# A change to a kernel

A Trainium2 kernel in raw Bass. Each change is traced through the code before it is run; then its result is given, and at the end why.

## The kernel

This version passes the check below. Parts that the changes do not touch are left out, as marked.

~~~python
from contextlib import ExitStack
import numpy as np
import concourse.bass as bass
from concourse import mybir
F32 = mybir.dt.float32
F32R = mybir.dt.float32r
I32 = mybir.dt.int32
ALU = mybir.AluOpType
ACT = mybir.ActivationFunctionType
AX = mybir.AxisListType
P = 128
B, N, C = 8, 256, 128
NC_ = 512
HEADS, D = 16, 8
QT = N // P
# ... lines 16 to 18 left out
TILES = B * QT
G = 4
T = HEADS // G
QUADS = B * T
ROWS = 32
SCALE = float(D) ** -0.5
EPS = 1e-5
E, I = 8, 512
IC = I // P
BANK = 512
def wait_for(engine, sem, value):
    if not isinstance(value, int) or value > 0:
        engine.wait_ge(sem, value)
def layernorm(vec, act, src, dst, stats, aggr, rstd, done):
# ... lines 33 to 43 left out
    def vector_norm(i, first=False):
# ... lines 45 to 48 left out
        vec.tensor_scalar(dst[:, i, :], src[:, i, :], aggr[:, i, 0:1], rstd[:, 1, i:i + 1],
                          ALU.subtract, ALU.mult).then_inc(norm_out, 1)
    return vector_stats, scalar_std, vector_norm
XUNITS = 2 * KT
# ... lines 53 to 55 left out
RING = 3
EARLY = TILES - QT
PAIR = G // 2
# ... lines 59 to 66 stand in the diff
        sb = lambda name, shape, dt=F32: ctx.enter_context(nc.sbuf_tensor(name, shape, dt))
        psum = lambda name, banks=1: ctx.enter_context(nc.psum_tensor(name, [P, banks * BANK], F32))
# ... lines 69 to 74 left out
        conf_filled, conf_copied = sem("conf_filled"), sem("conf_copied")
# ... lines 76 to 81 stand in the diff
        xt_filled, xt_copied = sem("xt_filled"), sem("xt_copied")
# ... lines 83 to 98 left out
        xn, xnT = sb("xn", [P, TILES, C]), sb("xnT", [P, N])
# ... lines 100 to 117 left out
        places_ps = logits_ps[:, BANK // 2:BANK // 2 + EARLY * E]
# ... lines 119 to 233 left out
        def _(pool):
# ... lines 235 to 260 left out
            def norm_rows(c):
                rows = slice(QT * c, QT * (c + 1))
                pool.wait_ge(m.aggr_in, QT * (c + 1))
                pool.tensor_scalar(m.var[:, rows], m.aggr[:, rows, 1], EPS, None, ALU.add).then_inc(var_in, 1)
                pool.wait_ge(var_in, c + 1)
                pool.tensor_tensor(m.rstd[:, 1, rows], m.var[:, rows], m.minus_half[:].to_broadcast([P, QT]), ALU.pow)\
                    .then_inc(rstd2_in, 1)
                pool.wait_ge(rstd2_in, c + 1)
                for t in range(QT * c, QT * (c + 1)):
                    pool.tensor_scalar(m.h[:, t, :], m.x[:, t, :], m.aggr[:, t, 0:1], m.rstd[:, 1, t:t + 1],
                                       ALU.subtract, ALU.mult).then_inc(m.norm_out, 1)
# ... lines 272 to 288 left out
            pool.tensor_copy(ident_r[:], m.ident[:]).then_inc(ident_done, 1)
# ... lines 290 to 294 left out
                fill_values(q)
# ... lines 296 to 303 stand in the diff
                    all_max = rowmax[:, par].rearrange("p (a g) q -> p a g q", a=2)
# ... lines 305 to 309 left out
                    pool.tensor_copy(slots[:, :, 0], all_max).then_inc(split_max, 1)
                    pool.wait_ge(split_max, 2 * q + 1)
                    pool.tensor_tensor(slots[:, :, 1], all_max, slots[:, :, 0], ALU.subtract).then_inc(split_max, 1)
# ... lines 313 to 315 left out
                if r == 3 and b == -1:
                    split_own(1)
                    add_bias(0)
# ... lines 319 to 324 stand in the diff
                    pool.affine_select(out=m.earlier[:], in_=m.earlier[:], compare_op=ALU.is_gt, fill=0.0, base=0,
                                       pattern=[[1, E], [-1, E]], channel_multiplier=0).then_inc(m.earlier_ready, 1)
                if s == 4:
                    iota = lambda out, pattern, base, per_partition: pool.iota(
                        out, pattern=pattern, base=base, channel_multiplier=per_partition,
                        allow_small_or_imprecise_dtypes=True).then_inc(m.consts, 1)
                    pool.memset(before[:], 1.0).then_inc(before_one, 1)
# ... lines 332 to 337 stand in the diff
                    pool.affine_select(out=before[:], in_=before[:], compare_op=ALU.is_gt, fill=0.0, base=0,
                                       pattern=[[1, P]], channel_multiplier=-1).then_inc(before_done, 1)
                    pool.wait_ge(before_done, 1)
                    pool.tensor_copy(m.before_r[:], before[:]).then_inc(m.consts, 1)
# ... lines 342 to 350 left out
        def _(act):
# ... lines 352 to 355 left out
            def copy_xT(c):
                act.wait_ge(xt_filled, c + 1)
                wait_for(act, v_filled, c)
                act.activation(xnT[:], bank("xT", c)[:, 0:N], ACT.Copy).then_inc(xt_copied, 1)
# ... lines 360 to 387 left out
            copy_xT(1)
            deviation(FIRST, TILES, 2)
            act.activation(warm[:, 1:2], m.eps[:], ACT.Exp)
# ... lines 391 to 397 stand in the diff
                        if 1 <= s <= QUADS:
                            act.wait_ge(pv_filled, s)
                            wait_for(act, out_filled, s - 1)
                            act.activation(pv_sb[:], pv_ps[:, 0:N], ACT.Copy).then_inc(pv_copied, 1)
# ... lines 402 to 428 left out
        def _(vec):
# ... lines 430 to 459 left out
            def normalize(q):
# ... lines 461 to 463 left out
                vec.reciprocal(rsum[:, par], quad_out[:, :, :, D:D + 1]).then_inc(rsum_ready, 1)
                vec.wait_ge(rsum_ready, q + 1)
                if t == 0:
                    wait_for(vec, attnT_filled, q // T)
# ... lines 468 to 476 stand in the diff
                    vec.tensor_copy(m.conf_all[:], conf_ps.rearrange("p (k e) -> p k e", e=E)).then_inc(conf_copied, 1)
# ... lines 478 to 524 stand in the diff
                    vec.bn_stats(m.stats[:, i, :], m.x[:, i, :]).then_inc(m.stats_in, 1)
# ... lines 526 to 553 left out
            def step(s, b, r):
                for w in range(MUNITS):
                    if has_scores(s + 2):
                        reduce_unit(s + 2, w)
                    if w == 1 and r == 1 and b >= 1:
# ... lines 559 to 561 left out
                        vec.tensor_tensor(tiles, bank("proj", b - 1)[:, 0:QT * C].rearrange("p (q c) -> p q c", c=C), tiles,
                                          ALU.add)\
                           .then_inc(proj_done, 1)
# ... lines 565 to 581 stand in the diff
                                      m.conf_all[:, 0].unsqueeze(1).to_broadcast([P, EARLY, E]), ALU.add).then_inc(m.z_done, 1)
                if has_scores(s + 2):
                    row_maxima(s + 2)
            steps(step)
        @block.tensor
        def _(pe):
            def transpose_x(c):
                pe.wait_ge(norm_out, QT * (c + 1))
                ps = free_bank(pe, "xT", c)
                for q in range(QT):
                    mm = pe.transpose(ps[:, q * P:(q + 1) * P], xn[:, QT * c + q, :], m.ident[:])
                mm.then_inc(xt_filled, 1)
            def project_keys_queries(c):
                pe.wait_ge(xt_copied, c + 1)
                ps = free_bank(pe, "kq", c)
                pe.matmul(ps[:, 0:N], wqkv[:, C:2 * C], xnT[:], start=True, stop=True)
                pe.matmul(ps[:, N:2 * N], wqkv[:, 0:C], xnT[:], start=True, stop=True).then_inc(kq_filled, 1)
            def project_values(c):
                ps = free_bank(pe, "v", c)
                for q in range(QT):
                    mm = pe.matmul(ps[:, q * C:(q + 1) * C], xnT[:, q * P:(q + 1) * P], wqkv[:, 2 * C:3 * C],
                                   start=True, stop=True)
                mm.then_inc(v_filled, 1)
            def max_half(q, w, a):
# ... lines 606 to 610 left out
                if w < G:
                    g, i = divmod(w, QT)
                    mm = pe.matmul(max_ps[w % 2][:, a * BANK:(a + 1) * BANK], blocks[rows, t, g, i * P:(i + 1) * P],
                                   keys[rows, t, 0:NC_], start=True, stop=True)
                else:
                    for i in range(QT):
                        first = a * BANK + i * N
                        mm = pe.matmul(max_ps[w % 2][:, first:first + N], blocks[rows, t, w - G, i * P:(i + 1) * P],
# ... lines 619 to 646 left out
            def transpose_out(q):
                pe.wait_ge(pv_copied, q + 1)
                ps = free_bank(pe, "out", q)
                for i in range(QT):
                    mm = pe.transpose(ps[:, i * P:(i + 1) * P], pv_sb[:, i * P:(i + 1) * P], m.ident[:])
                mm.then_inc(out_filled, 1)
            def transpose_attention(b):
                pe.wait_ge(out_done, T * (b + 1))
                ps = free_bank(pe, "attnT", b)
                for i in range(QT):
                    mm = pe.transpose(ps[:, i * P:(i + 1) * P], attn[:, i, :], m.ident[:])
                mm.then_inc(attnT_filled, 1)
            def project_out(b):
                pe.wait_ge(attnT_copied, b + 1)
                ps = free_bank(pe, "proj", b)
                for i in range(QT):
                    mm = pe.matmul(ps[:, i * C:(i + 1) * C], attnT[:, i, :], wproj[:], start=True, stop=True)
# ... lines 664 to 667 left out
            def early_rows(k):
                if k == 0:
                    pe.wait_ge(max_done, QUADS * MUNITS)
                    pe.wait_ge(half_const, 2)
                    pe.wait_ge(m.router_in, 48)
                    pe.matmul(conf_ps, m.ones[0:1, :], m.conf_rows[0:1, :], start=True, stop=True).then_inc(conf_filled, 1)
                if 1 <= k <= 4:
                    pe.wait_ge(rows_copied, k)
                    for t in range(4 * k - 4, min(4 * k, EARLY)):
                        mm = pe.matmul(logits_ps[:, t * E:(t + 1) * E], m.hT[:, t % 4 * P:(t % 4 + 1) * P], m.conf_w[:],
                                       start=True, stop=True)
                    if k == 4:
                        mm.then_inc(z_filled, 1)
                if k < 4:
                    pe.wait_ge(m.norm_out, min(4 * k + 4, EARLY))
# ... lines 683 to 695 stand in the diff
            pe.wait_ge(ident_done, 1)
# ... lines 697 to 708 left out
            def step(s, b, r):
                for i in range(GROUPS):
# ... lines 711 to 717 left out
                    if i == 1:
# ... lines 719 to 723 left out
                        if s == QUADS + 1:
# ... lines 725 to 746 stand in the diff
                        if r == 1 and 0 <= b < B - 2:
                            transpose_x(b + 2)
                        if r == 2 and b + 2 < B:
                            project_values(b + 2)
            steps(step)
class Memory:
    def __init__(self, nc, ctx):
        sb = lambda name, shape, dt=F32: ctx.enter_context(nc.sbuf_tensor(name, shape, dt))
        self.x = sb("x", [P, TILES, C])
        self.gate, self.up = sb("gate", [P, E, I]), sb("up", [P, E, I])
        self.ones = sb("ones", [P, P])
        self.eps = sb("eps_sb", [P, 1])
        self.ident = sb("ident", [P, P])
        sem = lambda name: ctx.enter_context(nc.semaphore(name))
        self.gate_up_in = sem("gate_up_in")
# ... lines 762 to 764 left out
        self.conf_w, self.conf_rows, self.conf_all = sb("conf_w", [P, E]), sb("conf_rows", [1, 2 * E]), sb("conf_all", [P, 2, E])
        self.hT, self.z = sb("hT", [P, 4 * P]), sb("z", [P, TILES, E])
        self.bids, self.pair, self.rank = sb("bids", [P, TILES, E]), sb("pair", [P, TILES, E, E]), sb("rank", [P, TILES, E])
# ... lines 768 to 774 stand in the diff
        self.consts, self.picks_ready, self.rows_ready = sem("route_consts"), sem("picks_ready"), sem("rows_ready")
        self.z_done, self.pairs_done, self.earlier_ready = sem("z_done"), sem("pairs_done"), sem("earlier_ready")
# ... lines 777 to 782 left out
SLOTS = (2 * TILES * P + E * (P - 1)) // P
SLOTS_PAD = -(-SLOTS // 4) * 4
PICKS = 2 * TILES * P
# ... lines 786 to 792 stand in the diff
def experts(nc, m, d, out):
    with ExitStack() as ctx:
        sem = lambda name: ctx.enter_context(nc.semaphore(name))
        sb = lambda name, shape, dt=F32: ctx.enter_context(nc.sbuf_tensor(name, shape, dt))
        psum = lambda name: ctx.enter_context(nc.psum_tensor(name, [P, BANK], F32))
# ... lines 798 to 801 left out
        gap_ready, weights_done = sem("gap_ready"), sem("weights_done")
        route = sem("route")
# ... lines 804 to 810 stand in the diff
        y_loaded = [sem(f"y_loaded{i}") for i in range(2 * CHUNKS)]
        x_loaded = [sem(f"x_loaded{i}") for i in range(4)]
        y_stored = [sem(f"y_stored{i}") for i in range(4)]
# ... lines 814 to 820 stand in the diff
        h_dram = nc.dram_tensor("h_rows", (TILES * P, C), F32, kind="Internal").ap()
        outs_dram = nc.dram_tensor("pick_outs", (PICKS + SLOTS_PAD * P, C), F32, kind="Internal").ap()
        down = sb("down", [P, E, IC, C])
# ... lines 824 to 841 left out
        gap, weight = sb("gap", [P, 2, TILES, 1]), sb("weight", [P, 2, TILES, 1])
        picked = sb("bid_picked", [P, 2, TILES, E])
        full = sb("full", [P, E, TILES])
        tiles_of, first, end = sb("tiles_of", [P, E]), sb("first_slot", [P, E]), sb("end_slot", [P, E])
        before_e = sb("before_e", [P, E, E])
        ended, slot_e = sb("ended", [1, SLOTS_PAD, E]), sb("slot_e", [1, SLOTS_PAD])
# ... lines 848 to 860 stand in the diff
        block = ctx.enter_context(nc.Block())
        def slots(step, last):
            for j in range(last):
                step(*divmod(j, 4))
        def exists(i, r, shift):
            return 0 <= 4 * i + r + shift < SLOTS
        def hot_lane(engine, i, k, t):
            return engine.tensor_scalar(lane_hot[:, i, :], m.lane_index[:], lane[:, k, t:t + 1], m.pick_id[:, k, t:t + 1],
                                        ALU.is_equal, ALU.mult)
        def hot_chunk(engine, i, k, t):
            return engine.tensor_scalar(chunk_hot[:, i, :], m.lane_index[:], chunk[:, k, t:t + 1], None, ALU.is_equal)
# ... lines 872 to 888 left out
        def _(pool):
            iota = lambda out, pattern, base, per_partition: pool.iota(
# ... lines 891 to 896 left out
            iota(spare_id[:], [[P, SLOTS_PAD]], PICKS + 1, 1)
            pool.wait_ge(const_start, 1)
            pool.affine_select(out=chunk_mask[:], in_=chunk_mask[:], compare_op=ALU.is_ge, fill=0.0, base=-TILES,
                               pattern=[[-TILES, E]], channel_multiplier=1).then_inc(const_ready, 1)
# ... lines 901 to 906 stand in the diff
                if j >= 4:
                    pool.wait_ge(xT_filled, j - 3)
                pool.indirect_dma_start(x_in[:, j % 4, :], None, h_dram,
                                        bass.IndirectOffsetOnAxis(ap=source[:, j:j + 1], axis=0))\
                    .then_inc(x_loaded[j % 4], 16)
            def store(j):
                if j == 0:
                    pool.wait_ge(sources_ready, 2)
                pool.wait_ge(y_copied, j + 1)
                pool.indirect_dma_start(outs_dram, bass.IndirectOffsetOnAxis(ap=target[:, j:j + 1], axis=0),
                                        y_out[:, j % 4, :], None).then_inc(y_stored[j % 4], 16)
# ... lines 918 to 925 left out
        def _(act):
# ... lines 927 to 929 left out
            def hot_chunks(a):
# ... lines 931 to 935 left out
                act.activation(chunk_hot[:, a * BATCH:(a + 1) * BATCH, :], distance[:, a], ACT.Relu, scale=-1.0,
                               bias=m.ones[:, 0:1]).then_inc(act_chunk, 1)
            act.wait_ge(chunks_ready, 2)
            hot_chunks(0)
# ... lines 940 to 966 stand in the diff
                    act.activation(y_in[:, 1, t, :], y_in[:, 1, t, :], ACT.Copy, scale=weight[:, 1, t, :]).then_inc(second_weighted, 1)
# ... lines 968 to 977 left out
            act.wait_ge(stored, 16 * CHUNKS)
# ... lines 979 to 992 stand in the diff
            vec.wait_ge(m.rows_ready, 7)
            vec.tensor_copy(chunk[early], chunk_i[early]).then_inc(chunks_ready, 1)
            vec.tensor_copy(lane[early], lane_i[early]).then_inc(chunks_ready, 1)
            vec.wait_ge(chunks_ready, 2)
# ... lines 997 to 1006 stand in the diff
            steps = [0]
            def then(op):
# ... lines 1009 to 1020 stand in the diff
            then(vec.tensor_tensor(pair, pair, late_higher[:], ALU.add))
            then(vec.tensor_reduce(m.rank[:, EARLY:], pair, axis=AX.X, op=ALU.add))
            late_top, late_place = m.top[:, :, EARLY:], m.place[:, EARLY:]
            vec.tensor_scalar(m.picks[:, EARLY:TILES, :], m.rank[:, EARLY:], 1.5, None, ALU.is_lt).then_inc(m.picks_ready, 1)
# ... lines 1025 to 1031 stand in the diff
            counts = t_ps[0][:, QT * E:(QT + 1) * E]
            vec.tensor_tensor(late_place, t_ps[0][:, 0:QT * E].rearrange("p (t e) -> p t e", e=E),
                              m.expert_rows[:].unsqueeze(1).to_broadcast([P, QT, E]), ALU.add)
# ... lines 1035 to 1040 left out
            vec.tensor_copy(m.row[late], m.row_f[late])
            then(vec.tensor_reduce(chunk_slot[:], chunk_tiles[:], axis=AX.X, op=ALU.add))
            vec.tensor_scalar(chunk_i[late], m.row[late], P.bit_length() - 1, None, ALU.logical_shift_right)
# ... lines 1044 to 1052 stand in the diff
            vec.tensor_scalar(slot_hot[:], slot_of[:], chunk_slot[:], None, ALU.is_equal).then_inc(slot_hot_ready, 1)
            then(vec.tensor_tensor(before_e[:], m.earlier[:], tiles_of[:].unsqueeze(1).to_broadcast([P, E, E]), ALU.mult))
            vec.wait_ge(map_filled, 1)
            vec.tensor_copy(chunk_map[:], gate_ps[0][:, 0:P]).then_inc(map_copied, 1)
# ... lines 1057 to 1062 left out
            vec.tensor_scalar(source[:], token[:], -1.0, 0.0, ALU.add, ALU.max).then_inc(sources_ready, 1)
# ... lines 1064 to 1069 left out
            vec.scalar_tensor_tensor(target[:], spare[:], -1.0, found[:], ALU.add, ALU.add).then_inc(sources_ready, 1)
# ... lines 1071 to 1074 left out
            for k in range(2):
                vec.tensor_tensor(gap[:, k], best[:, k], best[:, 1 - k], ALU.subtract).then_inc(gap_ready, 1)
            def copy_xT(j, r):
                vec.wait_ge(xT_filled, j + 1)
                wait_for(vec, up_filled, j - 1)
# ... lines 1080 to 1100 stand in the diff
                for t in range(c * CHUNK, (c + 1) * CHUNK):
                    vec.scalar_tensor_tensor(m.x[:, t, :], y_in[:, 0, t, :], weight[:, 0, t, :], m.x[:, t, :],
                                             ALU.mult, ALU.add).then_inc(first_added, 1)
# ... lines 1104 to 1106 left out
                vec.tensor_tensor(rows, rows, y_in[:, 1, c * CHUNK:(c + 1) * CHUNK, :], ALU.add).then_inc(summed, 1)
        @block.tensor
# ... lines 1109 to 1115 stand in the diff
                mm = pe.transpose(t_ps[0][:, i * P:(i + 1) * P], m.h[:, EARLY + i, :], m.ident[:])
            mm.then_inc(ht_filled, 1)
            idle(1)
            pe.wait_ge(ht_copied, 1)
            for i in range(QT):
                mm = pe.matmul(up_ps[1][:, i * E:(i + 1) * E], m.hT[:, i * P:(i + 1) * P], m.conf_w[:], start=True, stop=True)
            mm.then_inc(logits_filled, 1)
            counts = t_ps[0][:, 0:(QT + 1) * E]
            pe.wait_ge(m.consts, CONSTS)
            for t in range(EARLY):
                pe.matmul(counts, m.ones_r[:], m.picks[:, t, :].unsqueeze(1).to_broadcast([P, QT + 1, E]),
# ... lines 1127 to 1139 stand in the diff
            pe.matmul(counts, m.before_r[:], m.picks[:, EARLY:, :].rearrange("p t e -> p (t e)"), start=False, stop=False)
            for t in range(QT):
                mm = pe.matmul(t_ps[0][:, (t + 1) * E:(QT + 1) * E], m.ones_r[:],
                               m.picks[:, EARLY + t, :].unsqueeze(1).to_broadcast([P, QT - t, E]), start=False, stop=(t == QT - 1))
            mm.then_inc(place_filled, 1)
            map_early(6, EARLY_PICKS)
            for n in range(len(late_picks)):
                pe.wait_ge(late_chunk, n + 1)
                pe.wait_ge(late_lane, n + 1)
                i = EARLY_PICKS + n
                mm = pe.matmul(gate_ps[0][:, 0:P], chunk_hot[:, i, :], lane_hot[:, i, :], start=False, stop=(i == 2 * TILES - 1))
# ... lines 1151 to 1153 left out
            pe.matmul(gate_ps[1][:, 0:SLOTS_PAD], chunk_map[:], slot_hot[:], start=True, stop=True).then_inc(picks_found, 1)
            idle(12)
            pe.wait_ge(m.gate_up_in, 32 * E)
            pe.wait_ge(down_in, 16)
            pe.wait_ge(table_ready, 1)
            def expert(j):
                return pe.value_load(table[0:1, bass.ds(j, 1)], min_val=0, max_val=E - 1)
            def transpose_x(i, r, shift):
                j, r4 = 4 * i + r + shift, (r + shift) % 4
# ... lines 1163 to 1195 stand in the diff
    from concourse.bass_utils import run_bass_kernel_spmd
# ... lines 1197 to 1210 left out
~~~

## The check

Each version is built for the chip and then run in the instruction-level simulator with its race detector on. The run must end, and the outputs must be finite and agree with the reference within bounds. A version can fail by a data race, a semaphore race, a deadlock, NaN or inf, wrong values, a read of memory that it has not written, or a refusal by the build. The simulator fills memory that was never written with NaN and refuses most reads of bytes that still belong to an earlier tile. The race detector takes semaphore waits and drains, with what follows from them, as order. Queue order serves between TensorE's matmuls and transposes, except in the row-tile case below; on another engine it does not order a compute instruction's write after an earlier compute instruction's read, whatever the distance. It also counts as data races, when nothing orders them, two engines on one PSUM bank and 32-partition quadrant, reads included; two matmuls from different row tiles of one tiling mode into one bank and quadrant; and two Pool instructions in which different Q7 cores both read or both write the same 16 partitions, the cores being counted from each operand's start partition. A wait on an engine's compute instruction covers its earlier compute instructions. Most reads of SBUF or PSUM bytes last written under another tensor's name are refused, padding included.

## Change 1, to the kernel above

~~~diff
--- before.py
+++ after.py
@@ -59,8 +59,8 @@
 TILE = P // 2
 STEP = 4
 MAX_ROW = 3
-CONSTS = 6
-COUNTED = 4
+CONSTS = 7
+HUGE = 3.0e38
 def attend(nc, m, d):
     with ExitStack() as ctx:
         sem = lambda name: ctx.enter_context(nc.semaphore(name))
@@ -76,6 +76,7 @@
         ez_done, earlier_one, before_one, before_done = sem("ez_done"), sem("earlier_one"), sem("before_one"), sem("before_done")
         places_filled = sem("places_filled")
         before = sb("before", [P, P])
+        score, others, highest = sb("score", [P, EARLY, E]), sb("others", [P, EARLY, E]), sb("highest", [P, EARLY, 1])
         ez = sb("ez", [P, EARLY, E])
         half_const, var_in, rstd2_in = sem("half_const"), sem("ln2_var_in"), sem("ln2_rstd_in")
         stats_in, aggr_in, std_in, rstd_in, norm_out = [sem(n) for n in ("ln1_stats", "ln1_aggr", "ln1_std", "ln1_rstd", "ln1_norm")]
@@ -296,8 +297,6 @@
             pool.wait_ge(bias_in, 16)
             pool.wait_ge(mask_ready, 2)
             def step(s, b, r):
-                if s == QUADS - 2:
-                    norm_rows(B - 2)
                 if has_scores(s + 1):
                     par, q = (s + 1) % 2, s + 1
                     slots = maxes[:, par, :, 0:2 * G].rearrange("p q (a h g) -> p a h g q", a=2, h=2)
@@ -319,6 +318,8 @@
                     add_bias(1)
                 if r == 0 and 2 <= b < B:
                     norm_rows(b - 2)
+                if s == QUADS - 2:
+                    norm_rows(B - 2)
                 if s == 0:
                     pool.memset(m.earlier[:], 1.0).then_inc(earlier_one, 1)
                     pool.wait_ge(earlier_one, 1)
@@ -332,6 +333,7 @@
                     iota(m.lane_index[:], [[1, P]], 0, 0)
                     iota(m.pick_id[:], [[TILES * P, 2], [1, TILES]], 1, TILES)
                     iota(m.expert_rows[:], [[TILES * P, E]], 0, 0)
+                    iota(m.firstness[:], [[-1, E]], E, 0)
                     pool.memset(m.picks[:, TILES, :].bitcast(F32), 0.0).then_inc(m.consts, 1)
                     pool.memset(m.ones_r[:].bitcast(F32), 1.0).then_inc(m.consts, 1)
                     pool.wait_ge(before_one, 1)
@@ -391,7 +393,7 @@
             def step(s, b, r):
                 par = s % 2
                 for u in range(XUNITS):
-                    if s == QUADS - 1 and u == 2:
+                    if s == QUADS - 1 and u == 8:
                         act.wait_ge(m.z_done, 1)
                         act.activation(ez[:], m.z[:, 0:EARLY], ACT.Exp, scale=-1.0).then_inc(ez_done, 1)
                     if u == 4:
@@ -468,9 +470,7 @@
                 vec.tensor_tensor(attn[:, :, G * D * t:G * D * (t + 1)].rearrange("p q (g k) -> p q g k", g=G),
                                   quad_out[:, :, :, 0:D], rsum[:, par].to_broadcast([P, QT, G, D]), ALU.mult)\
                    .then_inc(out_done, 1)
-            pairs = [P, EARLY, E, E]
-            higher = xn[:].rearrange("p i c -> p (i c)")[:, 0:EARLY * E * E].rearrange("p (t e f) -> p t e f", e=E, f=E)
-            copies = [(QUADS - 2, 1), (QUADS - 2, 2), (QUADS - 2, 4), (QUADS - 2, 5)]
+            copies = [(QUADS - 2, 2), (QUADS - 2, 4), (QUADS - 2, 5), (QUADS - 1, 2)]
             def copy_rows(k):
                 if k == 0:
                     vec.wait_ge(conf_filled, 1)
@@ -478,47 +478,36 @@
                 vec.wait_ge(rows_filled, k + 1)
                 n = min(4, EARLY - 4 * k)
                 vec.tensor_copy(m.hT[:, 0:n * P], rows_ps[:, 0:n * P]).then_inc(rows_copied, 1)
+            tops = [0]
+            def then(op):
+                tops[0] += 1
+                op.then_inc(m.pairs_done, 1)
+                vec.wait_ge(m.pairs_done, tops[0])
+            early = [P, EARLY, E]
+            over_experts = lambda ap: ap.to_broadcast(early)
             def early_bids():
                 bids = m.bids[:, 0:EARLY]
                 vec.wait_ge(ez_done, 1)
-                vec.tensor_scalar(bids, ez[:], 1.0, None, ALU.add).then_inc(m.pairs_done, 1)
-                vec.wait_ge(m.pairs_done, 1)
-                vec.reciprocal(bids, bids).then_inc(m.pairs_done, 1)
-                vec.wait_ge(m.pairs_done, 2)
-                vec.tensor_tensor(bids, bids, m.conf_all[:, 1].unsqueeze(1).to_broadcast([P, EARLY, E]), ALU.mult)\
-                   .then_inc(m.pairs_done, 1)
-                vec.wait_ge(m.pairs_done, 3)
-                vec.wait_ge(xt_filled, B)
-                vec.tensor_tensor(higher, bids.unsqueeze(2).to_broadcast(pairs), bids.unsqueeze(3).to_broadcast(pairs), ALU.is_gt)\
-                   .then_inc(m.pairs_done, 1)
-                pair = m.pair[:, 0:EARLY]
-                vec.tensor_tensor(pair, bids.unsqueeze(2).to_broadcast(pairs), bids.unsqueeze(3).to_broadcast(pairs), ALU.is_equal)\
-                   .then_inc(m.pairs_done, 1)
-            def early_picks():
-                pair, rank = m.pair[:, 0:EARLY], m.rank[:, 0:EARLY]
-                vec.wait_ge(m.earlier_ready, 1)
-                vec.wait_ge(m.pairs_done, 5)
-                vec.tensor_tensor(pair, pair, m.earlier[:].unsqueeze(1).to_broadcast(pairs), ALU.mult).then_inc(m.pairs_done, 1)
-                vec.wait_ge(m.pairs_done, 6)
-                vec.tensor_tensor(pair, pair, higher, ALU.add).then_inc(m.pairs_done, 1)
-                vec.wait_ge(m.pairs_done, 7)
-                vec.tensor_reduce(rank, pair, axis=AX.X, op=ALU.add).then_inc(m.pairs_done, 1)
-                vec.wait_ge(m.pairs_done, 8)
-                vec.tensor_scalar(m.picks[:, 0:EARLY, :], rank, 1.5, None, ALU.is_lt).then_inc(m.picks_ready, 1)
-                for k in range(2):
-                    vec.tensor_scalar(m.top[:, k, 0:EARLY], rank, float(k), None, ALU.is_equal).then_inc(m.pairs_done, 1)
+                then(vec.tensor_scalar(bids, ez[:], 1.0, None, ALU.add))
+                then(vec.reciprocal(bids, bids))
+                then(vec.tensor_tensor(bids, bids, m.conf_all[:, 1].unsqueeze(1).to_broadcast(early), ALU.mult))
+            def pick_highest(k, bids):
+                vec.wait_ge(m.consts, CONSTS)
+                then(vec.tensor_reduce(highest[:, :, 0], bids, axis=AX.X, op=ALU.max))
+                then(vec.tensor_tensor(score[:], bids, over_experts(highest[:]), ALU.is_equal))
+                then(vec.tensor_tensor(score[:], score[:], m.firstness[:].unsqueeze(1).to_broadcast(early), ALU.mult))
+                then(vec.tensor_reduce(highest[:, :, 0], score[:], axis=AX.X, op=ALU.max))
+                then(vec.tensor_tensor(m.top[:, k, 0:EARLY], score[:], over_experts(highest[:]), ALU.is_equal))
+            def early_first():
+                pick_highest(0, m.bids[:, 0:EARLY])
+                then(vec.scalar_tensor_tensor(others[:], m.top[:, 0, 0:EARLY], -HUGE, m.bids[:, 0:EARLY], ALU.mult, ALU.add))
+            def early_second():
+                pick_highest(1, others[:])
+                vec.tensor_tensor(m.picks[:, 0:EARLY, :], m.top[:, 0, 0:EARLY], m.top[:, 1, 0:EARLY], ALU.add).then_inc(m.picks_ready, 1)
             def early_places():
-                place = m.place[:, 0:EARLY]
                 vec.wait_ge(places_filled, 1)
-                vec.wait_ge(m.consts, CONSTS)
-                vec.tensor_tensor(place, places_ps.rearrange("p (t e) -> p t e", e=E),
-                                  m.expert_rows[:].unsqueeze(1).to_broadcast([P, EARLY, E]), ALU.add).then_inc(m.rows_ready, 1)
-                vec.wait_ge(m.pairs_done, 10)
-                vec.wait_ge(m.rows_ready, 1)
-                for k in range(2):
-                    vec.tensor_tensor(m.picked[:, k, 0:EARLY], m.top[:, k, 0:EARLY], place, ALU.mult).then_inc(m.rows_ready, 1)
-                vec.wait_ge(m.rows_ready, 3)
-                vec.tensor_reduce(m.row_f[:, :, 0:EARLY], m.picked[:, :, 0:EARLY], axis=AX.X, op=ALU.add).then_inc(m.rows_ready, 1)
+                vec.tensor_tensor(m.place[:, 0:EARLY], places_ps.rearrange("p (t e) -> p t e", e=E),
+                                  m.expert_rows[:].unsqueeze(1).to_broadcast(early), ALU.add).then_inc(m.rows_ready, 1)
             def row_statistics(c):
                 vec.wait_ge(proj_done, c + 1)
                 for i in range(QT * c, QT * (c + 1)):
@@ -565,17 +554,18 @@
                         row_statistics(b - 1)
                     if w == 1 and r == 0 and 0 <= b < B - 2:
                         normalize_x(b + 2)
-                    if w == 2 and s == QUADS - 1:
+                    if w == 0 and s == QUADS:
                         early_bids()
+                        early_first()
                     if w == 3 and 1 <= s <= QUADS:
                         normalize(s - 1)
-                    if w == 4 and s == QUADS - 1:
-                        early_picks()
                     if w == 4 and s == QUADS:
+                        early_second()
+                    if w == 2 and s == QUADS + 1:
                         early_places()
                     if (s, w) in copies:
                         copy_rows(copies.index((s, w)))
-                if s == QUADS - 2:
+                if s == QUADS - 1:
                     vec.wait_ge(z_filled, 1)
                     vec.wait_ge(conf_copied, 1)
                     vec.tensor_tensor(m.z[:, 0:EARLY], logits_ps[:, 0:EARLY * E].rearrange("p (t e) -> p t e", e=E),
@@ -683,13 +673,13 @@
                     for t in range(4 * k, min(4 * k + 4, EARLY)):
                         mm = pe.transpose(rows_ps[:, t % 4 * P:(t % 4 + 1) * P], m.h[:, t, :], m.ident[:])
                     mm.then_inc(rows_filled, 1)
-            def count_rows(first, last):
-                for t in range(first, last):
+            def count_rows():
+                pe.matmul(places_ps, m.before_r[:], m.picks[:, 0:EARLY, :].rearrange("p t e -> p (t e)"), start=True, stop=False)
+                for t in range(EARLY - 1):
                     n = EARLY - 1 - t
                     mm = pe.matmul(places_ps[:, (t + 1) * E:EARLY * E], m.ones_r[:],
                                    m.picks[:, t, :].unsqueeze(1).to_broadcast([P, n, E]), start=False, stop=(t == EARLY - 2))
-                if last == EARLY - 1:
-                    mm.then_inc(places_filled, 1)
+                mm.then_inc(places_filled, 1)
             def idle_rows(turns):
                 for _ in range(turns):
                     pe.matmul(rows_ps[:, 0:P], m.ident[:], m.ident[:], start=True, stop=True)
@@ -725,22 +715,23 @@
                             idle_rows(1)
                         if r == 1 and b >= 1:
                             project_out(b - 1)
+                        if s == QUADS + 1:
+                            pe.wait_ge(m.picks_ready, 1)
+                            pe.wait_ge(m.consts, CONSTS)
+                            count_rows()
                         if r == 2 and b + 2 < B:
                             project_keys_queries(b + 2)
                     if i in (3, 5) and has_scores(s):
                         for k in (i - 3, i - 2):
                             pv_tile(s, k)
                     if s == QUADS and i == 3:
-                        pe.wait_ge(m.picks_ready, 1)
-                        pe.wait_ge(m.consts, CONSTS)
-                        pe.matmul(places_ps, m.before_r[:], m.picks[:, 0:EARLY, :].rearrange("p t e -> p (t e)"), start=True, stop=False)
-                        count_rows(0, COUNTED)
+                        idle_rows(2)
                     if i == 3 and 1 <= s <= QUADS:
                         transpose_out(s - 1)
-                    if s == QUADS - 2 and i >= 1:
-                        early_rows(i - 1)
+                    if s in (QUADS - 2, QUADS - 1) and i in (1, 3, 5):
+                        early_rows(3 * (s - QUADS + 2) + i // 2)
                     if s == QUADS and i == 5:
-                        count_rows(COUNTED, EARLY - 1)
+                        idle_rows(2)
                     if i == 5:
                         if r == 0 and b >= 1:
                             transpose_attention(b - 1)
@@ -768,7 +759,7 @@
         self.earlier = sb("earlier", [P, E, E])
         self.before_r, self.ones_r = sb("before_r", [P, P], F32R), sb("ones_r", [P, P], F32R)
         self.lane_index, self.pick_id = sb("lane_index", [P, P]), sb("pick_id", [P, 2, TILES])
-        self.expert_rows = sb("expert_rows", [P, E])
+        self.expert_rows, self.firstness = sb("expert_rows", [P, E]), sb("firstness", [P, E])
         self.picks, self.top = sb("picks", [P, TILES + 1, E], F32R), sb("top", [P, 2, TILES, E])
         self.place, self.picked = sb("place", [P, TILES, E]), sb("picked", [P, 2, TILES, E])
         self.row_f, self.row = sb("row_f", [P, 2, TILES]), sb("row", [P, 2, TILES], I32)
@@ -786,7 +777,8 @@
 EARLY_PICKS = 2 * EARLY
 BATCH = 9
 ACT_HOTS = 2 * BATCH
-POOL_HOTS = 6
+POOL_HOTS = EARLY_PICKS - ACT_HOTS
+VECTOR_LANES = 22
 LATE_CONSTS = 5
 CHUNKS = 4
 CHUNK = TILES // CHUNKS
@@ -804,7 +796,7 @@
         place_filled, table_ready = sem("place_filled"), sem("table_ready")
         h_stored = sem("h_stored")
         chunks_ready, early_lane, late_lane = sem("chunks_ready"), sem("early_lane"), sem("late_lane")
-        act_chunk, pool_chunk, early_chunk, late_chunk = sem("act_chunk"), sem("pool_chunk"), sem("early_chunk"), sem("late_chunk")
+        act_chunk, pool_chunk, pool_lane, late_chunk = sem("act_chunk"), sem("pool_chunk"), sem("pool_lane"), sem("late_chunk")
         distances = sem("distances")
         map_filled, map_copied, slot_hot_ready = sem("map_filled"), sem("map_copied"), sem("slot_hot_ready")
         picks_found, sources_ready = sem("picks_found"), sem("sources_ready")
@@ -814,7 +806,7 @@
         xT_filled, xT_copied = sem("xT_filled"), sem("xT_copied")
         gate_filled, up_filled = sem("gate_filled"), sem("up_filled")
         silu_done, act_done = sem("silu_done"), sem("act_done")
-        gate_staged, up_staged = sem("gate_staged"), sem("up_staged")
+        actT_filled, actT_copied = sem("actT_filled"), sem("actT_copied")
         y_filled, y_copied = sem("y_filled"), sem("y_copied")
         second_weighted = sem("second_weighted")
         first_added, summed, stored = sem("first_added"), sem("summed"), sem("stored")
@@ -848,13 +840,13 @@
         table = sb("table", [1, SLOTS_PAD], I32)
         x_in = sb("x_in", [P, 4, C])
         xT = sb("xT", [P, 2, P])
-        silu, staged = sb("silu", [P, 2, I]), sb("staged", [P, 2, 2, I])
+        silu, hidden = sb("silu", [P, 2, I]), sb("hidden", [P, 2, I])
         hiddenT = sb("hiddenT", [P, 2, IC, P])
         y_out = sb("y_out", [P, 4, C])
         y_in = sb("y_in", [P, 2, TILES, C])
         t_ps = [psum(f"t_ps{i}") for i in range(2)]
         gate_ps, up_ps = [psum(f"gate_ps{i}") for i in range(2)], [psum(f"up_ps{i}") for i in range(2)]
-        spare_ps = psum("spare_ps")
+        at_ps = [psum(f"at_ps{i}") for i in range(2)]
         xT_ps, y_ps = t_ps
         early_picks = [(k, t) for k in range(2) for t in range(EARLY)]
         late_picks = [(k, t) for k in range(2) for t in range(EARLY, TILES)]
@@ -901,6 +893,8 @@
             pool.wait_ge(chunks_ready, 2)
             for i in range(ACT_HOTS, ACT_HOTS + POOL_HOTS):
                 hot_chunk(pool, i, *early_picks[i]).then_inc(pool_chunk, 1)
+            for i in range(VECTOR_LANES, EARLY_PICKS):
+                hot_lane(pool, i, *early_picks[i]).then_inc(pool_lane, 1)
             pool.wait_ge(h_stored, 32)
             pool.wait_ge(sources_ready, 1)
             def load(j):
@@ -940,27 +934,18 @@
             act.wait_ge(m.z_done, 2)
             act.activation(m.bids[:, EARLY:], m.z[:, EARLY:], ACT.Sigmoid).then_inc(conf_done, 1)
             hot_chunks(1)
-            def stage(j, r):
-                e = act.value_load(table[0:1, bass.ds(j, 1)], min_val=0, max_val=E - 1)
-                wait_for(act, up_filled, j - 1)
-                act.activation(staged[:, r % 2, 0], m.gate[:, bass.ds(e, 1), :].rearrange("p a i -> p (a i)"), ACT.Copy)\
-                   .then_inc(gate_staged, 1)
-                act.activation(staged[:, r % 2, 1], m.up[:, bass.ds(e, 1), :].rearrange("p a i -> p (a i)"), ACT.Copy)\
-                   .then_inc(up_staged, 1)
             def step(i, r):
                 j = 4 * i + r
-                if exists(i, r, 1):
-                    stage(j + 1, r + 1)
                 if exists(i, r, 0):
                     act.wait_ge(gate_filled, j + 1)
                     wait_for(act, act_done, j - 1)
                     act.activation(silu[:, r % 2, :], gate_ps[r % 2][:], ACT.Silu).then_inc(silu_done, 1)
-            act.wait_ge(table_ready, 1)
-            act.wait_ge(m.gate_up_in, 32 * E)
-            stage(0, 0)
-            act.wait_ge(gap_ready, 2)
-            act.activation(weight[:], gap[:], ACT.Sigmoid).then_inc(weights_done, 1)
-            slots(step, SLOTS)
+                if exists(i, r, -1):
+                    act.wait_ge(actT_filled, j)
+                    wait_for(act, y_filled, j - 2)
+                    act.activation(hiddenT[:, (r - 1) % 2], at_ps[(r - 1) % 2][:].rearrange("p (c n) -> p c n", n=P),
+                                   ACT.Copy).then_inc(actT_copied, 1)
+            slots(step, SLOTS + 1)
             def weigh_second(c):
                 act.wait_ge(y_loaded[2 * c + 1], 16)
                 for t in range(c * CHUNK, (c + 1) * CHUNK):
@@ -979,14 +964,19 @@
         @block.vector
         def _(vec):
             early = (slice(None), slice(None), slice(0, EARLY))
-            vec.wait_ge(m.rows_ready, 4)
-            vec.tensor_copy(m.row[early], m.row_f[early]).then_inc(m.rows_ready, 1)
+            vec.wait_ge(m.rows_ready, 1)
+            for k in range(2):
+                vec.tensor_tensor(m.picked[:, k, 0:EARLY], m.top[:, k, 0:EARLY], m.place[:, 0:EARLY], ALU.mult).then_inc(m.rows_ready, 1)
             vec.wait_ge(late_std, 1)
             vec.reciprocal(m.rstd[:, 1, EARLY:], m.rstd[:, 0, EARLY:]).then_inc(late_rstd, 1)
             vec.wait_ge(late_rstd, 1)
             for i in range(EARLY, TILES):
                 vec.tensor_scalar(m.h[:, i, :], m.x[:, i, :], m.aggr[:, i, 0:1], m.rstd[:, 1, i:i + 1],
                                   ALU.subtract, ALU.mult).then_inc(late_norm, 1)
+            vec.wait_ge(m.rows_ready, 3)
+            vec.tensor_reduce(m.row_f[early], m.picked[early], axis=AX.X, op=ALU.add).then_inc(m.rows_ready, 1)
+            vec.wait_ge(m.rows_ready, 4)
+            vec.tensor_copy(m.row[early], m.row_f[early]).then_inc(m.rows_ready, 1)
             vec.wait_ge(m.rows_ready, 5)
             vec.tensor_scalar(chunk_i[early], m.row[early], P.bit_length() - 1, None, ALU.logical_shift_right).then_inc(m.rows_ready, 1)
             vec.tensor_scalar(lane_i[early], m.row[early], P - 1, None, ALU.bitwise_and).then_inc(m.rows_ready, 1)
@@ -997,10 +987,10 @@
             def early_lanes(first, last):
                 for i in range(first, last):
                     hot_lane(vec, i, *early_picks[i]).then_inc(early_lane, 1)
-            early_lanes(0, 6)
+            early_lanes(0, 4)
             vec.wait_ge(ht_filled, 1)
             vec.tensor_copy(m.hT[:, 0:QT * P], t_ps[0][:, 0:QT * P]).then_inc(ht_copied, 1)
-            early_lanes(6, 13)
+            early_lanes(4, 11)
             vec.wait_ge(logits_filled, 1)
             vec.tensor_tensor(m.z[:, EARLY:], up_ps[1][:, 0:QT * E].rearrange("p (t e) -> p t e", e=E),
                               m.conf_all[:, 0].unsqueeze(1).to_broadcast([P, QT, E]), ALU.add).then_inc(m.z_done, 1)
@@ -1009,12 +999,13 @@
                 steps[0] += 1
                 op.then_inc(route, 1)
                 vec.wait_ge(route, steps[0])
-            early_lanes(13, 16)
+            early_lanes(11, 14)
             vec.wait_ge(conf_done, 1)
             late = m.bids[:, EARLY:]
             then(vec.tensor_tensor(late, late, m.conf_all[:, 1].unsqueeze(1).to_broadcast([P, QT, E]), ALU.mult))
             pairs = [P, QT, E, E]
             this, other, pair = late.unsqueeze(3).to_broadcast(pairs), late.unsqueeze(2).to_broadcast(pairs), m.pair[:, EARLY:]
+            vec.wait_ge(m.earlier_ready, 1)
             vec.tensor_tensor(late_higher[:], other, this, ALU.is_gt)
             then(vec.tensor_tensor(pair, other, this, ALU.is_equal))
             then(vec.tensor_tensor(pair, pair, m.earlier[:].unsqueeze(1).to_broadcast(pairs), ALU.mult))
@@ -1025,7 +1016,7 @@
             for k in range(2):
                 op = vec.tensor_scalar(late_top[:, k], m.rank[:, EARLY:], float(k), None, ALU.is_equal)
             then(op)
-            early_lanes(16, 20)
+            early_lanes(14, 18)
             late = (slice(None), slice(None), slice(EARLY, TILES))
             vec.wait_ge(place_filled, 1)
             vec.wait_ge(const_ready, LATE_CONSTS)
@@ -1044,9 +1035,7 @@
             then(vec.tensor_scalar(lane_i[late], m.row[late], P - 1, None, ALU.bitwise_and))
             vec.tensor_copy(chunk[late], chunk_i[late])
             then(vec.tensor_copy(lane[late], lane_i[late]))
-            for i in range(ACT_HOTS + POOL_HOTS, EARLY_PICKS):
-                hot_chunk(vec, i, *early_picks[i]).then_inc(early_chunk, 1)
-            early_lanes(20, EARLY_PICKS)
+            early_lanes(18, VECTOR_LANES)
             for n, (k, t) in enumerate(late_picks):
                 hot_chunk(vec, EARLY_PICKS + n, k, t).then_inc(late_chunk, 1)
                 hot_lane(vec, EARLY_PICKS + n, k, t).then_inc(late_lane, 1)
@@ -1080,21 +1069,21 @@
                 vec.tensor_copy(xT[:, r % 2, :], xT_ps[:, 0:P]).then_inc(xT_copied, 1)
             def step(i, r):
                 j = 4 * i + r
-                if exists(i, r, 1):
-                    copy_xT(j + 1, r + 1)
                 if exists(i, r, 0):
                     vec.wait_ge(silu_done, j + 1)
                     vec.wait_ge(up_filled, j + 1)
-                    wait_for(vec, y_filled, j - 1)
-                    vec.tensor_tensor(hiddenT[:, r % 2].rearrange("p c n -> p (c n)"), up_ps[r % 2][:], silu[:, r % 2, :], ALU.mult)\
+                    wait_for(vec, actT_filled, j - 1)
+                    vec.tensor_tensor(hidden[:, r % 2, :], up_ps[r % 2][:], silu[:, r % 2, :], ALU.mult)\
                        .then_inc(act_done, 1)
-                if exists(i, r, -1):
-                    vec.wait_ge(y_filled, j)
-                    if j >= 5:
-                        vec.wait_ge(y_stored[(r - 1) % 4], (i if r >= 1 else i - 1) * 16)
-                    vec.tensor_copy(y_out[:, (r - 1) % 4, :], y_ps[:, 0:C]).then_inc(y_copied, 1)
+                if exists(i, r, 1):
+                    copy_xT(j + 1, r + 1)
+                if exists(i, r, -2):
+                    vec.wait_ge(y_filled, j - 1)
+                    if j >= 6:
+                        vec.wait_ge(y_stored[(r - 2) % 4], (i if r >= 2 else i - 1) * 16)
+                    vec.tensor_copy(y_out[:, (r - 2) % 4, :], y_ps[:, 0:C]).then_inc(y_copied, 1)
             copy_xT(0, 0)
-            slots(step, SLOTS + 1)
+            slots(step, SLOTS + 2)
             vec.wait_ge(weights_done, 1)
             for c in range(CHUNKS):
                 vec.wait_ge(y_loaded[2 * c], 16)
@@ -1109,7 +1098,7 @@
         def _(pe):
             def idle(turns):
                 for _ in range(turns):
-                    pe.matmul(spare_ps[:, 0:P], m.ident[:], m.ident[:], start=True, stop=True)
+                    pe.matmul(at_ps[0][:, 0:P], m.ident[:], m.ident[:], start=True, stop=True)
             idle(4)
             pe.wait_ge(late_norm, QT)
             for i in range(QT):
@@ -1127,13 +1116,14 @@
                           start=(t == 0), stop=False)
             def map_early(first, last):
                 for i in range(first, last):
-                    pe.wait_ge(early_lane, i + 1)
+                    if i < VECTOR_LANES:
+                        pe.wait_ge(early_lane, i + 1)
+                    else:
+                        pe.wait_ge(pool_lane, i - VECTOR_LANES + 1)
                     if i < ACT_HOTS:
                         pe.wait_ge(act_chunk, i // BATCH + 1)
-                    elif i < ACT_HOTS + POOL_HOTS:
+                    else:
                         pe.wait_ge(pool_chunk, i - ACT_HOTS + 1)
-                    else:
-                        pe.wait_ge(early_chunk, i - ACT_HOTS - POOL_HOTS + 1)
                     pe.matmul(gate_ps[0][:, 0:P], chunk_hot[:, i, :], lane_hot[:, i, :], start=(i == 0), stop=False)
             map_early(0, 6)
             pe.wait_ge(m.picks_ready, 2)
@@ -1163,33 +1153,37 @@
                 pe.wait_ge(x_loaded[r4], (i + (r + shift) // 4) * 16 + 16)
                 wait_for(pe, xT_copied, j)
                 pe.transpose(xT_ps[:, 0:P], x_in[:, r4, :], m.ident[:]).then_inc(xT_filled, 1)
-            def hidden_rows(ps, weights, x):
-                for c in range(IC):
-                    mm = pe.matmul(ps[:, c * P:(c + 1) * P], weights[:, c * P:(c + 1) * P], x, start=True, stop=True)
-                return mm
             def step(i, r):
                 j = 4 * i + r
                 if exists(i, r, 0):
+                    e = expert(j)
                     pe.wait_ge(xT_copied, j + 1)
-                    pe.wait_ge(gate_staged, j + 1)
                     wait_for(pe, silu_done, j - 1)
-                    hidden_rows(gate_ps[r % 2], staged[:, r % 2, 0], xT[:, r % 2, :]).then_inc(gate_filled, 1)
-                    pe.wait_ge(up_staged, j + 1)
+                    pe.matmul(gate_ps[r % 2][:], xT[:, r % 2, :], m.gate[:, bass.ds(e, 1), :].rearrange("p a i -> p (a i)"),
+                              start=True, stop=True).then_inc(gate_filled, 1)
                     wait_for(pe, act_done, j - 1)
-                    hidden_rows(up_ps[r % 2], staged[:, r % 2, 1], xT[:, r % 2, :]).then_inc(up_filled, 1)
+                    pe.matmul(up_ps[r % 2][:], xT[:, r % 2, :], m.up[:, bass.ds(e, 1), :].rearrange("p a i -> p (a i)"),
+                              start=True, stop=True).then_inc(up_filled, 1)
                 if exists(i, r, 1):
                     transpose_x(i, r, 1)
-                if exists(i, r, -1):
-                    e = expert(j - 1)
-                    pe.wait_ge(act_done, j)
-                    wait_for(pe, y_copied, j - 1)
+                if exists(i, r, -2):
+                    e = expert(j - 2)
+                    pe.wait_ge(actT_copied, j - 1)
+                    wait_for(pe, y_copied, j - 2)
                     for c in range(IC):
-                        mm = pe.matmul(y_ps[:, 0:C], hiddenT[:, (r - 1) % 2, c, :],
+                        mm = pe.matmul(y_ps[:, 0:C], hiddenT[:, r % 2, c, :],
                                        down[:, bass.ds(e, 1), c, :].rearrange("p a h -> p (a h)"),
                                        start=(c == 0), stop=(c == IC - 1))
                     mm.then_inc(y_filled, 1)
+                if exists(i, r, -1):
+                    pe.wait_ge(act_done, j)
+                    wait_for(pe, actT_copied, j - 2)
+                    for c in range(IC):
+                        mm = pe.transpose(at_ps[(r - 1) % 2][:, c * P:(c + 1) * P],
+                                          hidden[:, (r - 1) % 2, c * P:(c + 1) * P], m.ident[:])
+                    mm.then_inc(actT_filled, 1)
             transpose_x(0, 0, 0)
-            slots(step, SLOTS + 1)
+            slots(step, SLOTS + 2)
 def kernel(x, ctx_2048, L0_xattn_w_qkv, L0_xattn_w_proj, L0_xattn_b_proj, L0_ffn_conf_w, L0_ffn_conf_b,
            L0_ffn_gate_w, L0_ffn_up_w, L0_ffn_down_w, L0_ffn_wealth):
     import concourse.bacc as bacc
~~~

### Trace

1. Hunks, in order.
- CONSTS goes from 6 to 7, COUNTED is removed and HUGE is added.
- attend gains `score`, `others` and `highest`.
- Pool: `norm_rows(B - 2)` moves later inside step QUADS-2, and an iota into `m.firstness` is added.
- ScalarE: the `ez` activation moves from u == 2 to u == 8 of step QUADS-1.
- VectorE: early ranking by pairs becomes two maximum passes; `copies` and the z addition move later.
- TensorE: `count_rows` becomes one call at QUADS+1, `early_rows` spreads over two steps, and idle matmuls are added.
- Memory gains `firstness`.
- experts: POOL_HOTS becomes 10 and VECTOR_LANES 22; `pool_lane` replaces `early_chunk`; `actT_filled`/`actT_copied` replace the staging semaphores; `hidden` replaces `staged`; two `at_ps` banks replace `spare_ps`.
- ScalarE of experts: `stage` and its calls go, the weight activation goes, and an `at_ps` copy is added.
- VectorE and TensorE of experts: hidden is computed as rows and then transposed, with y two slots behind.

2. Constants. The increments of `m.consts` are iotas of lane_index, pick_id, expert_rows and firstness, memsets of picks and ones_r, and the copy to before_r: 4 + 2 + 1 = 7. This equals CONSTS. `pick_highest` waits for 7 before it reads `m.firstness`, so its writer is ordered.

3. Early rows. TILES = 16, EARLY = 14, QUADS = 32. `3 * (s - QUADS + 2) + i // 2` gives k = 0, 1, 2 at s = 30 and 3, 4, 5 at s = 31. k = 5 does nothing. Copies 0..3 stand at (30,2), (30,4), (30,5), (31,2). TensorE k = 4 at (31,3) waits `rows_copied` 4, supplied by copy 3, which waits `rows_filled` 4 from k = 3 at (31,1). `norm_out` must reach 14 for k = 3; pool calls norm_rows(6) at s = 30, and row statistics for c = 6 come at s = 29 (b = 7, r = 1). The chain advances.

4. Does `ez` at u == 8 block itself? It waits `z_done`, made by VectorE at the end of s = 31, which needs z_filled from TensorE at i = 3 and normalize(30). The latter needs `pv_copied`, made by ScalarE at u = 4, earlier than 8. KT is not printed, so the existence of u = 8 cannot be confirmed; attention over 512 + 256 keys would give six tiles and twelve units. No cycle appears in printed lines.

5. Picks. `then` increments `pairs_done` and waits for it after every operation, so rewriting `score` and `highest` is ordered. `others` gets top × -3e38 + bid, finite. Firstness is 8..1, so equal bids resolve to the lowest expert. Picks are top0 + top1. At s = 32, w = 4 VectorE increments `picks_ready`; TensorE waits for it at s = 33, i = 1; VectorE reads places at (33,2) after `places_filled`. z's read of the shared `logits_ps` bank precedes picks_ready on VectorE, so count_rows does not collide.

6. Row numbers. `rows_ready` runs 1 (places), 3 (picked), 4 (reduce), 5 (copy), 7 (chunk and lane integers). Each wait names the right total. Early hots: indices 0..17 ScalarE, 18..27 Pool; lanes 0..21 VectorE (4, 11, 14, 18, 22), 22..27 Pool. `pool_lane` reaches 6 and the last wait asks 27 - 22 + 1 = 6. Pool reads lane after chunks_ready 2, the lane copy. Closed.

7. Expert pipeline, slot j. TensorE fills gate and up; ScalarE makes silu; VectorE writes `hidden[r % 2]` after `actT_filled` j - 1, when slot j - 2 has been transposed. At j = 0 and 1 the guards vanish. At j = 5, the transposes of slot 4 overwrite `at_ps[0]` after actT_copied 3, the copy of slot 2. hiddenT for slot 4 waits y_filled 3, the use of slot 2. y for slot 3 waits actT_copied 4 and y_copied 3. VectorE copies y of slot j - 2; from j = 6 the y_stored count is i or i - 1, for example j = 6: r = 2, i = 1, 16 for slot 0. The loops run to SLOTS + 2 on TensorE and VectorE and SLOTS + 1 on ScalarE, which drains each pipeline.

8. Space and operands. PSUM in experts is 2 + 2 + 2 + 2 = 8 banks, the full count. `staged` (8 KiB a partition) becomes `hidden` (4 KiB), while attend grows by under 1 KiB; the total cannot be formed. The idle matmuls use `at_ps[0]` only before the expert transposes, on the same queue. f32 matmuls with 512 columns fill one bank.

9. Waits belonging to the removed ScalarE block. Gone: `act.wait_ge(gap_ready, 2)` and `act.activation(weight[:], gap[:], ACT.Sigmoid).then_inc(weights_done, 1)`. The waits `table_ready` and `gate_up_in` survive on TensorE, which now reads the weights itself. gate_staged and up_staged have no waiter left. Does anything else increment `weights_done`? The added lines contain no such increment and no write to `weight`. VectorE still has `vec.wait_ge(weights_done, 1)` after `slots(step, SLOTS + 2)`. In printed code that wait can never be met. The unseen lines 968 to 977 are unchanged, and the passing version had the writer in the block removed.

10. Consequences. VectorE stops before `first_added` and `summed`, so `act.wait_ge(stored, 16 * CHUNKS)` cannot be reached with all results stored. Separately, `weigh_second` on ScalarE waits only `y_loaded` in its printed lines and then reads `scale=weight[:, 1, t, :]`, which nobody writes. VectorE does finish the y copies before its stuck wait, so that read may be reached and would take NaN or foreign bytes. Whether a left-out line holds it back is not visible.

11. Weighing. The early routing and the transposed expert pipeline close. The lost sigmoid leaves a semaphore with a waiter and no increment: VectorE hangs on every schedule. The unwritten read of `weight` on ScalarE is the rival symptom, dependent on unseen lines. The forecast is a hang at `weights_done`, with the unwritten read as second choice.

Verdict before the run: it deadlocks (chance of passing: 4 in 100).

### Result

The version read memory that it had not written, or went out of bounds.

~~~text
RuntimeError: Attempt to read data for sbuf tensor weight (id: 101) accessed memory that's potentially conflicting with
  - blocks (line 67, 
~~~

## Trying a fix

Steps 9 and 10 found it: the tensor `weight` (id 101) is read by `weigh_second` after the change removed its only printed writer, the sigmoid of `gap`. The message is cut after "line 67". The repair must restore write and `weights_done`, after `gap_ready` 2 and before the slots.

~~~diff
--- before.py
+++ after.py
@@ -946,4 +946,6 @@
                     act.activation(hiddenT[:, (r - 1) % 2], at_ps[(r - 1) % 2][:].rearrange("p (c n) -> p c n", n=P),
                                    ACT.Copy).then_inc(actT_copied, 1)
+            act.wait_ge(gap_ready, 2)
+            act.activation(weight[:], gap[:], ACT.Sigmoid).then_inc(weights_done, 1)
             slots(step, SLOTS + 1)
             def weigh_second(c):
~~~

VectorE issues both `gap` subtractions before `copy_xT(0, 0)`, so the restored wait closes no cycle. The sigmoid precedes every Silu, so VectorE's `silu_done` waits cover the write, and that order likely reaches `weigh_second` through the stored and reloaded rows. `weights_done` regains its increment. What remains is a race or wrong values that the stopped run hid, in the new early routing or in left-out lines; the recounted expert pipeline closes. Chance of passing: 86 in 100.

The patched version passed the check.

The pass confirms that the lost sigmoid and its increment were the fault, and shows no second one (not run on a chip). The patch cures it and keeps the transposed expert pipeline. "The repair must restore write" and increment "before the slots" is too strong: VectorE waits for `weights_done` only after its own slots, so the pair could also stand after ScalarE's, with a wait on `weights_done` before `weigh_second`. That the order reaches `weigh_second` through the stored and reloaded rows rests on left-out lines.

## Why change 1 failed

The rule is the check's own: most reads of bytes last written under another tensor's name are refused, and this one was. Before the change, `act.wait_ge(gap_ready, 2)` and the sigmoid stood ahead of ScalarE's slots, so the weights were written under their own name before either engine used them.

A chip would be harmed too: with no increment, VectorE waits for ever, and the second picks are scaled by leftover bytes. That follows from the printed code; the calls of `weigh_second` are left out, but the refused read shows that it is reached.

The trace in hindsight. Step 10 left the choice open, and step 11 ranked it wrongly. Step 10 saw a read of `scale=weight[:, 1, t, :]`, "which nobody writes", but step 11 called it "dependent on unseen lines" and put the hang first. A stuck VectorE does not stop the other engines, whereas a refused read ends the run when it executes.

The printed lines leave the way to that read open: step 10 itself says that VectorE finishes the y copies before its wait, so the stores can proceed, and the printed guard in `weigh_second` is `act.wait_ge(y_loaded[2 * c + 1], 16)`, not `weights_done`. Step 10 also said "NaN or foreign bytes"; the message shows the second.

To carry over. When a removed block held the only write of a tensor and the increment that announces it, list every reader on every engine: one not guarded by that semaphore can read unwritten bytes before the guarded waiter shows up as a hang.
